# Setup loads redistributed between the two hardware DMA queues, second x tile fetched early, startup waits on the trig tables relaxed

A Trainium2 kernel in raw Bass, reviewed for correctness before it was run.

## The reference

~~~python
import numpy as np
import jax
import jax.numpy as jnp
def _softmax(x, axis=-1):
    return jax.nn.softmax(x, axis=axis)
def _gelu(x):
    return jax.nn.gelu(x, approximate=True)
def _silu(x):
    return jax.nn.silu(x)
def _sigmoid(x):
    return jax.nn.sigmoid(x)
def _layernorm(x, axis=-1, eps=1e-05):
    m = jnp.mean(x, axis=axis, keepdims=True)
    v = jnp.var(x, axis=axis, keepdims=True)
    return (x - m) / jnp.sqrt(v + eps)
def _scatter_add(tgt, idx, src, axis=0):
    return tgt.at[idx].add(src)
def _segment_sum(src, seg, n):
    return jax.ops.segment_sum(src, seg, n)
kernel_name = 'mk_xattn_ffn_d1_seqx_r4_b2c8f8'
def setup_inputs(seed: int=0):
    np.random.seed(seed)
    _w = jnp.asarray
    def _rec_inputs():
        import jax
        import jax.numpy as jnp
        _rk = jax.random.key(seed)
        x = 7.22e-05 + 1 * jax.random.normal(jax.random.fold_in(_rk, 1), (16, 128, 512), jnp.float32)
        _lenS = 128 - jax.random.randint(jax.random.fold_in(_rk, 7), (16,), 0, max(1, 128 // 4) + 1, jnp.int32)
        _lenS2 = 128 - jax.random.randint(jax.random.fold_in(_rk, 8), (16,), 0, max(1, 128 // 4) + 1, jnp.int32)
        _ctx_1024P = jax.random.normal(jax.random.fold_in(_rk, 11), (16, 16, 256), jnp.float32)
        _ctx_1024c = jax.random.dirichlet(jax.random.fold_in(_rk, 511), 0.3 * jnp.ones((16,), jnp.float32), (16, 128))
        _ctx_1024t = jnp.einsum('bsk,bkd->bsd', _ctx_1024c, _ctx_1024P)
        _ctx_1024t = _ctx_1024t * jax.lax.rsqrt(jnp.mean(jnp.square(_ctx_1024t)) + 1e-12) * 0.953939
        ctx_1024 = -1.39393e-06 + 0.999914 * (_ctx_1024t + 0.3 * jax.random.normal(jax.random.fold_in(_rk, 611), (16, 128, 256), jnp.float32))
        fside_BxSx2_0 = jax.random.uniform(jax.random.fold_in(_rk, 12), (16, 128, 2), jnp.float32, 0.0, 0.999707)
        return (x, ctx_1024, fside_BxSx2_0)
    x, ctx_1024, fside_BxSx2_0 = _rec_inputs()
    def _L0_xattn_setup():
        import jax, jax.numpy as jnp
        import numpy as np
        DIM = 512
        CTX_DIM = 256
        N_HEADS = 32
        HEAD_DIM = DIM // N_HEADS
        POS_DIM = 2
        B, N, CTXN = (2, 512, 512)
        ROPE_BASE = 10000.0
        def apply_axial_rope(x, pos):
            b, n, h, d = x.shape
            p = pos.shape[-1]
            dpa = d // p
            half = dpa // 2
            freqs = ROPE_BASE ** (-jnp.arange(half, dtype=x.dtype) / half)
            ang = pos[..., :, None] * freqs
            cos = jnp.cos(ang)[:, :, None, :, :]
            sin = jnp.sin(ang)[:, :, None, :, :]
            xr = x.reshape(b, n, h, p, half, 2)
            x1, x2 = (xr[..., 0], xr[..., 1])
            out = jnp.stack([x1 * cos - x2 * sin, x1 * sin + x2 * cos], axis=-1)
            return out.reshape(b, n, h, d)
        key = jax.random.key(seed)
        ks = jax.random.split(key, 8)
        x = jax.random.normal(ks[0], (B, N, DIM), jnp.float32)
        ctx = jax.random.normal(ks[1], (B, CTXN, CTX_DIM), jnp.float32)
        pos_map = jax.random.uniform(ks[2], (B, N, POS_DIM), jnp.float32)
        ctx_pos_map = jax.random.uniform(ks[3], (B, CTXN, POS_DIM), jnp.float32)
        Wq = jax.random.normal(ks[4], (DIM, DIM), jnp.float32) / np.sqrt(DIM)
        Wkv = jax.random.normal(ks[5], (CTX_DIM, 2 * DIM), jnp.float32) / np.sqrt(CTX_DIM)
        Wout = jax.random.normal(ks[6], (DIM, DIM), jnp.float32) / np.sqrt(DIM)
        bout = jnp.zeros((DIM,), jnp.float32)
        return {'x': x, 'ctx': ctx, 'pos_map': pos_map, 'ctx_pos_map': ctx_pos_map, 'Wq': Wq, 'Wkv': Wkv, 'Wout': Wout, 'bout': bout}
    _L0_xattn_all = _L0_xattn_setup()
    _L0_xattn_in = {k: v for k, v in _L0_xattn_all.items() if k in ('Wq', 'Wkv', 'Wout', 'bout')}
    del _L0_xattn_all
    def _L0_ffn_setup():
        import jax, jax.numpy as jnp
        import numpy as np
        N_ACTIVE = 32
        key = jax.random.key(seed)
        ks = jax.random.split(key, 6)
        B, T, D, G, GD = (4, 512, 512, 1024, 64)
        x = jax.random.normal(ks[0], (B, T, D), jnp.float32)
        Wc = jax.random.normal(ks[1], (G, D), jnp.float32) * D ** (-0.5)
        temperature = jnp.array(1.0, jnp.float32)
        genes = jax.random.normal(ks[2], (G, GD), jnp.float32) * 0.02
        Wd = jax.random.normal(ks[3], (D, GD), jnp.float32) * GD ** (-0.5)
        Wu = jax.random.normal(ks[4], (D, GD), jnp.float32) * 0.02
        norm_w = jnp.ones((D,), jnp.float32)
        scale = jnp.array(0.1, jnp.float32)
        return {'x': x, 'Wc': Wc, 'temperature': temperature, 'genes': genes, 'Wd': Wd, 'Wu': Wu, 'norm_w': norm_w, 'scale': scale}
    _L0_ffn_all = _L0_ffn_setup()
    _L0_ffn_in = {k: v for k, v in _L0_ffn_all.items() if k in ('Wc', 'temperature', 'genes', 'Wd', 'Wu', 'norm_w', 'scale')}
    del _L0_ffn_all
    return {'x': x, 'ctx_1024': ctx_1024, 'fside_BxSx2_0': fside_BxSx2_0, 'L0_xattn_Wq': _L0_xattn_in['Wq'], 'L0_xattn_Wkv': _L0_xattn_in['Wkv'], 'L0_xattn_Wout': _L0_xattn_in['Wout'], 'L0_xattn_bout': _L0_xattn_in['bout'], 'L0_ffn_Wc': _L0_ffn_in['Wc'], 'L0_ffn_temperature': _L0_ffn_in['temperature'], 'L0_ffn_genes': _L0_ffn_in['genes'], 'L0_ffn_Wd': _L0_ffn_in['Wd'], 'L0_ffn_Wu': _L0_ffn_in['Wu'], 'L0_ffn_norm_w': _L0_ffn_in['norm_w'], 'L0_ffn_scale': _L0_ffn_in['scale']}
def reference(x, ctx_1024, fside_BxSx2_0, L0_xattn_Wq, L0_xattn_Wkv, L0_xattn_Wout, L0_xattn_bout, L0_ffn_Wc, L0_ffn_temperature, L0_ffn_genes, L0_ffn_Wd, L0_ffn_Wu, L0_ffn_norm_w, L0_ffn_scale):
    import jax
    import jax.numpy as jnp
    def _L0_xattn_ref(x, ctx, pos_map, ctx_pos_map, Wq, Wkv, Wout, bout):
        import jax, jax.numpy as jnp
        import numpy as np
        DIM = 512
        CTX_DIM = 256
        N_HEADS = 32
        HEAD_DIM = DIM // N_HEADS
        POS_DIM = 2
        B, N, CTXN = (2, 512, 512)
        ROPE_BASE = 10000.0
        def apply_axial_rope(x, pos):
            b, n, h, d = x.shape
            p = pos.shape[-1]
            dpa = d // p
            half = dpa // 2
            freqs = ROPE_BASE ** (-jnp.arange(half, dtype=x.dtype) / half)
            ang = pos[..., :, None] * freqs
            cos = jnp.cos(ang)[:, :, None, :, :]
            sin = jnp.sin(ang)[:, :, None, :, :]
            xr = x.reshape(b, n, h, p, half, 2)
            x1, x2 = (xr[..., 0], xr[..., 1])
            out = jnp.stack([x1 * cos - x2 * sin, x1 * sin + x2 * cos], axis=-1)
            return out.reshape(b, n, h, d)
        b, n, _ = x.shape
        ctx_n = ctx.shape[1]
        q = (x @ Wq).reshape(b, n, N_HEADS, HEAD_DIM)
        k, v = jnp.split(ctx @ Wkv, 2, axis=-1)
        k = k.reshape(b, ctx_n, N_HEADS, HEAD_DIM)
        v = v.reshape(b, ctx_n, N_HEADS, HEAD_DIM)
        q = apply_axial_rope(q, pos_map)
        k = apply_axial_rope(k, ctx_pos_map)
        scale = 1.0 / np.sqrt(HEAD_DIM).astype(np.float32)
        logits = jnp.einsum('bqhd,bkhd->bhqk', q, k) * scale
        w = jax.nn.softmax(logits, axis=-1)
        attn = jnp.einsum('bhqk,bkhd->bqhd', w, v)
        attn = attn.reshape(b, n, N_HEADS * HEAD_DIM)
        return attn @ Wout + bout
    def _L0_ffn_ref(x, Wc, temperature, genes, Wd, Wu, norm_w, scale):
        import jax, jax.numpy as jnp
        import numpy as np
        N_ACTIVE = 32
        eps = jnp.finfo(x.dtype).eps
        xn = x * jax.lax.rsqrt(jnp.mean(x * x, axis=-1, keepdims=True) + eps) * norm_w
        logits = jnp.einsum('btd,gd->btg', xn, Wc) / jnp.clip(temperature, 0.1)
        top_vals, top_idx = jax.lax.top_k(logits, N_ACTIVE)
        expr_w = jax.nn.softmax(top_vals, axis=-1)
        expressed = jnp.einsum('btk,btkc->btc', expr_w, genes[top_idx])
        down = jnp.tanh(jnp.einsum('btc,dc->btd', expressed, Wd))
        up = jnp.einsum('btc,dc->btd', expressed, Wu)
        return down * xn * up * scale
    x = x + _L0_xattn_ref(_layernorm(x, axis=-1), ctx_1024, fside_BxSx2_0, fside_BxSx2_0, L0_xattn_Wq, L0_xattn_Wkv, L0_xattn_Wout, L0_xattn_bout)
    x = x + _L0_ffn_ref(_layernorm(x, axis=-1), L0_ffn_Wc, L0_ffn_temperature, L0_ffn_genes, L0_ffn_Wd, L0_ffn_Wu, L0_ffn_norm_w, L0_ffn_scale)
    return x
_drawn_inputs = setup_inputs
def setup_inputs(seed=0):
    import zlib
    import numpy as np
    out = dict(_drawn_inputs(seed))
    spreads = {'L0_xattn_bout': (0.0, 0.1), 'L0_ffn_norm_w': (1.0, 0.6)}
    factors = {'L0_ffn_Wc': 29.715, 'L0_ffn_genes': 28.03, 'L0_ffn_Wd': 27.683, 'L0_ffn_Wu': 27.892}
    for name, (base, spread) in spreads.items():
        noise = np.random.default_rng([zlib.crc32(name.encode()), seed]).standard_normal(out[name].shape)
        drawn = base * np.exp(spread * noise) if base else spread * noise
        out[name] = jnp.asarray(drawn.astype(out[name].dtype))
    for name, factor in factors.items():
        out[name] = (out[name] * factor).astype(out[name].dtype)
    return out
~~~

## The kernel before

This version passed the check below.

Parts that the change does not touch are left out, as marked.

~~~python
from contextlib import ExitStack
import concourse.bass as bass
from concourse import mybir
P = 128
TILES = 16
DIM, CTX = 512, 256
HEADS, HD = 32, 16
GENES, GD = 1024, 64
TOP = 32
XK, CK, GK = DIM // P, CTX // P, GENES // P
XSLOTS = 6
GROUPS = 4
GH = HEADS // GROUPS
LN_EPS = 1e-5
RMS_EPS = 2.0 ** -23
UNIT = 2048.0
REMOVED = -3.0e38
ROPE_FREQS = [10000.0 ** (-j / 4) for j in range(4)]
TWO_PI_HI, TWO_PI_LO = 6.28125, 6.283185307179586 - 6.28125
f32, f32r = mybir.dt.float32, mybir.dt.float32r
f16, i32 = mybir.dt.float16, mybir.dt.int32
ALU = mybir.AluOpType
ACT = mybir.ActivationFunctionType
def build(nc, x, ctx, pos, wq, wkv, wout, bout, wc, temp, genes, wd, wu, norm_w, scale, out):
    stack = ExitStack()
    with stack:
        def sb(name, shape, dt=f32):
            return stack.enter_context(nc.sbuf_tensor(name, shape, dt))
        def ps(name):
            return stack.enter_context(nc.psum_tensor(name, [P, 1024], f32))
        def sem(name):
            return stack.enter_context(nc.semaphore(name))
# ... lines 33 to 35 left out
        wcT_h, wcT_l = sb("wcT_h", [P, XK, GENES], f32r), sb("wcT_l", [P, XK, GENES], f32r)
        wduT_h, wduT_l = sb("wduT_h", [2 * GD, 2 * DIM], f32r), sb("wduT_l", [GD, 2 * DIM], f32r)
        genes_sb = sb("genes_sb", [P, GK, 2 * GD])
        du_raw = sb("du_raw", [P, 2, XK, 2 * GD])
        bout_sb = sb("bout_sb", [P, DIM])
        norm_sb = sb("norm_sb", [P, XK])
        wc_scale = sb("wc_scale", [P, XK])
# ... lines 43 to 46 left out
        ident16 = sb("ident16", [P, P], f16)
        pos_raw = sb("pos_raw", [TILES, 2 * P])
        cos_t, sin_t = sb("cos_t", [P, TILES * 8]), sb("sin_t", [P, TILES * 8])
        stage_a = sb("stage_a", [P, 4096])
        stage_b = sb("stage_b", [P, 6144])
        wc_raw = stage_a[:, :].rearrange("p (g d) -> p g d", d=DIM)
        wkv_raw = stage_b[:, 0:2048]
        wq_raw = stage_b[:, 2048:4096]
        wout_raw = stage_b[:, 4096:6144]
        probs = [stage_a[:, 0:1024], stage_a[:, 1024:2048]]
        gene_w = stage_a[:, 2048:3072]
# ... lines 58 to 74 left out
        yn = sb("yn", [P, DIM])
        angle = attn[:, 0:3 * TILES * 8].rearrange("p (n a) -> p n a", n=3)
        turns = yn[:, 0:TILES * 8].bitcast(i32)
        yT_h, yT_l = sb("yT_h", [P, DIM], f32r), sb("yT_l", [P, DIM], f32r)
        down = sb("down", [P, DIM])
# ... lines 80 to 91 left out
        up_factor = sb("up_factor", [P, 1])
        eT_h = sb("eT_h", [2 * GD, P], f32r)
        eT_hl = sb("eT_hl", [2 * GD, P], f32r)
        score_a, score_b, dense, gene = ps("score_a"), ps("score_b"), ps("dense"), ps("gene")
        s_wq, s_wkv, s_wout, s_wc, s_du, s_small, s_genes, s_pos = (sem(n) for n in (
            "wq_in", "wkv_in", "wout_in", "wc_in", "du_in", "small_in", "genes_in", "pos_in"))
        s_posT = sem("pos_in_psum")
        s_ident = sem("ident_ready")
        s_pool_setup = sem("pool_setup")
        s_setup = sem("dve_setup")
        s_wq_h, s_wkv_h, s_wout_h, s_duT_h = (sem(n) for n in ("wq_h_done", "wkv_h_done", "wout_h_done", "duT_h_done"))
        s_wcT = sem("wcT_in_psum")
        s_duT = sem("duT_in_psum")
        s_trig = sem("trig_ready")
        s_angle, s_scales, s_consts, s_up = (sem(n) for n in (
            "angles_ready", "scales_ready", "constants_ready", "up_weights_scaled"))
# ... lines 108 to 142 left out
        s_ntop, s_gexp, s_gw, s_ginv = (sem(n) for n in ("neg_top_done", "gene_exp_done", "gene_w_done", "inv_gene_sum_done"))
        s_wT = [sem(f"gene_wT{n}_in_psum") for n in range(2)]
        s_wTr = [sem(f"gene_wT{n}_read") for n in range(2)]
        s_upf, s_eT, s_eT_h, s_eT_l = (sem(n) for n in ("up_factor_done", "eT_in_psum", "eT_h_done", "eT_l_done"))
        s_dn, s_upp, s_tanh, s_t1, s_t2, s_y = (sem(n) for n in (
            "down_in_psum", "up_in_psum", "tanh_done", "t1_done", "t2_done", "y_done"))
        s_out = sem("out_stored")
        def slot(t):
            if isinstance(t, int):
                return x_ring[:, (t % XSLOTS) * DIM:(t % XSLOTS + 1) * DIM]
            return x_ring[:, bass.ds((t % XSLOTS) * DIM, DIM)]
        def trig(table, t):
            at = table[:, t * 8:(t + 1) * 8] if isinstance(t, int) else table[:, bass.ds(t * 8, 8)]
            return at.unsqueeze(1).broadcast_to([P, 2 * HEADS, 8])
        q_parts, k_parts = parts[:, 0:HEADS], parts[:, HEADS:2 * HEADS]
        def head_major(t, n):
            return t[:, n * DIM:(n + 1) * DIM].rearrange("p (h d) -> p h d", d=HD)
        def pair_in(n, m):
            at = n * HEADS + 2 * m
            return parts[:, at:at + 2].rearrange("p h l d -> p (h l d)")
        def rows_of(t, head):
            r = 64 * (head % 2)
            return t[r:r + 64, (head // 2) * P:(head // 2 + 1) * P]
        wcT_bank = (score_a, score_b, gene, score_a)
        score_of = [score_a, score_b, score_a, score_b]
        scoreT_of = [score_b, score_a, score_b, score_a]
        block = stack.enter_context(nc.Block())
        def last_tile(t):
            return isinstance(t, int) and t == TILES - 1
        def first(t):
            return isinstance(t, int) and t == 0
        def hold(eng):
            eng.wait_ge(s_trig, 1)
        def run(eng, begin, filling, iteration, draining):
            begin()
            for i in range(2, 5):
                filling(*(i - n if i >= n else None for n in range(5)))
            with eng.Fori(5, TILES) as i:
                iteration(i, i - 1, i - 2, i - 3, i - 4)
            for i in range(TILES, TILES + 4):
                draining(*(i - n if i - n < TILES else None for n in range(5)))
        @block.sync
        def _(sp):
            def load_x(t):
                if isinstance(t, int):
                    src = x[t]
                else:
                    src = x[bass.ds(t, 1)].rearrange("o p n -> p (o n)")
                sp.dma_start(slot(t), src).then_inc(s_x, 16)
            def load_ctx(t):
                if isinstance(t, int):
                    src = ctx[t]
                else:
                    src = ctx[bass.ds(t, 1)].rearrange("o p n -> p (o n)")
                sp.dma_start(ctx_sb[:], src).then_inc(s_ctx, 16)
            def store(t):
                sp.wait_ge(s_y, t + 1)
                if isinstance(t, int):
                    dst = out[t]
                else:
                    dst = out[bass.ds(t, 1)].rearrange("o p n -> p (o n)")
                sp.dma_start(dst, slot(t)).then_inc(s_out, 16)
            sp.dma_start(pos_raw[:], pos.rearrange("t p c -> t (p c)")).then_inc(s_pos, 16)
            load_x(0)
            load_ctx(0)
            sp.dma_start(wkv_raw, wkv.rearrange("(k p) n -> p k n", p=P)).then_inc(s_wkv, 16)
            sp.dma_start(wc_raw, wc.rearrange("(g p) d -> p g d", p=P)).then_inc(s_wc, 16)
            def next_x(t):
                loaded, stored = (t + 1) * 16, (t + 2 - XSLOTS) * 16
                sp.wait_ge(s_x, loaded)
                if not isinstance(t, int) or t >= XSLOTS:
                    sp.wait_ge(s_out, stored)
                load_x(t + 1)
            def next_ctx(t):
                sp.wait_ge(s_cT, t + 1)
                load_ctx(t + 1)
            def shift(t):
                sp.wait_ge(s_nmT_sb, t + 1)
                for n, row in enumerate((48, 49, 112, 113)):
                    sp.dma_start(qT[row:row + 1, :],
                                 neg_maxT[n * 16:(n + 1) * 16, :]).then_inc(s_shift, 16)
            def iteration(l, a, b, c, d):
                if l is not None and not (isinstance(l, int) and l == TILES - 1):
                    next_x(l)
                if a is not None and not (isinstance(a, int) and a == TILES - 1):
                    next_ctx(a)
                if b is not None:
                    shift(b)
                if d is not None:
                    store(d)
            for i in range(XSLOTS):
                iteration(*(i - n if i >= n else None for n in range(5)))
            with sp.Fori(XSLOTS, TILES - 1) as i:
                iteration(i, i - 1, i - 2, i - 3, i - 4)
            for i in range(TILES - 1, TILES + 4):
                iteration(*(i - n if i - n < TILES else None for n in range(5)))
            sp.wait_ge(s_out, TILES * 16)
        @block.gpsimd
        def _(pool):
            pool.memset(ident[:], 0.0).then_inc(s_pool_setup, 1)
            pool.wait_ge(s_pool_setup, 1)
            pool.affine_select(out=ident[:], in_=ident[:], compare_op=ALU.not_equal, fill=1.0, base=0,
                               pattern=[[-1, P]], channel_multiplier=1).then_inc(s_ident, 1)
            pool.memset(minus_half[:], -0.5).then_inc(s_pool_setup, 1)
            pool.wait_ge(s_pool_setup, 2)
            def ln1(t):
                pool.wait_ge(s_var1, t + 1)
                pool.tensor_tensor(rstd1[:], var1[:], minus_half[:], ALU.pow).then_inc(s_rstd1, 1)
            def add_bout(t):
                hold(pool)
                pool.wait_ge(s_xn, t + 1)
                pool.tensor_tensor(slot(t), slot(t), bout_sb[:], ALU.add).then_inc(s_xb, 1)
            def rope(t, n):
                def halves(m):
                    return m[:, n * DIM:(n + 1) * DIM].rearrange("p (a j) -> p a j", j=8)
                hold(pool)
                pool.wait_ge((s_q_sb, s_k_sb)[n], t + 1)
                if not first(t):
                    pool.wait_ge(s_rot[n], t)
                pool.tensor_tensor(halves(qk_cos), halves(qk_sb), trig(cos_t, t), ALU.mult).then_inc(s_cosm[n], 1)
                pool.tensor_tensor(halves(qk_sin), halves(qk_sb), trig(sin_t, t), ALU.mult).then_inc(s_sinm[n], 1)
            def rope_sum(t, n):
                c = qk_cos[:, n * DIM:(n + 1) * DIM].rearrange("p (two h j) -> p two h j", two=2, j=8)
                s = qk_sin[:, n * DIM:(n + 1) * DIM].rearrange("p (two h j) -> p two h j", two=2, j=8)
                o = turned[:, n * DIM:(n + 1) * DIM].rearrange("p (h two j) -> p h two j", two=2, j=8)
                pool.wait_ge(s_cosm[n], t + 1)
                pool.wait_ge(s_sinm[n], t + 1)
                if not first(t):
                    pool.wait_ge(s_hi[n], t)
                    pool.wait_ge(s_lo[n], t)
                pool.tensor_tensor(o[:, :, 0], c[:, 0], s[:, 1], ALU.subtract)
                pool.tensor_tensor(o[:, :, 1], c[:, 1], s[:, 0], ALU.add).then_inc(s_rot[n], 1)
            def split_lo(t, n):
                pool.wait_ge(s_rot[n], t + 1)
                pool.wait_ge(s_hi[n], t + 1)
                if not first(t):
                    pool.wait_ge(s_tr[2 * n + 1], t)
                to = (q_parts[:, :, 1], k_parts[:, :, 2])[n]
                pool.tensor_tensor(to, head_major(turned, n), (q_parts, k_parts)[n][:, :, 0],
                                   ALU.subtract).then_inc(s_lo[n], 1)
            def ln2(t):
                pool.wait_ge(s_var2, t + 1)
                if not first(t):
                    pool.wait_ge(s_normx, t)
                pool.tensor_tensor(rstd2[:], var2[:], minus_half[:], ALU.pow).then_inc(s_norm2, 1)
            def finish(t):
                hold(pool)
                pool.wait_ge(s_t2, t + 1)
                pool.tensor_tensor(slot(t), slot(t), down[:], ALU.add).then_inc(s_y, 1)
            pool.wait_ge(s_trig, 1)
            def iteration(l, a, b, c, d):
                if a is not None:
                    add_bout(a)
                    rope(a, 1)
                    rope(a, 0)
                    rope_sum(a, 0)
                    rope_sum(a, 1)
                    split_lo(a, 0)
                    split_lo(a, 1)
                if d is not None:
                    finish(d)
                if l is not None:
                    ln1(l)
                if b is not None:
                    ln2(b)
            filling = iteration
            def draining(l, a, b, c, d):
                if a is not None:
                    rope(a, 1)
                    rope(a, 0)
                    rope_sum(a, 0)
                    rope_sum(a, 1)
                    split_lo(a, 0)
                    add_bout(a)
                    split_lo(a, 1)
                if d is not None:
                    finish(d)
                if b is not None:
                    ln2(b)
            def begin():
                ln1(0)
                pool.wait_ge(s_split_q, 1)
                rope(0, 1)
                rope_sum(0, 1)
                ln1(1)
                rope(0, 0)
                rope_sum(0, 0)
                split_lo(0, 1)
                split_lo(0, 0)
                pool.wait_ge(s_small, 16 * 4)
                add_bout(0)
            run(pool, begin, filling, iteration, draining)
        @block.scalar
        def _(act):
            act.dma_start(wq_raw, wq.rearrange("(k p) n -> p k n", p=P)).then_inc(s_wq, 16)
            act.dma_start(norm_sb[:], norm_w).then_inc(s_small, 16)
            act.dma_start(knob[:, 0:1], temp.rearrange("(o n) -> o n", o=1).broadcast_to([P, 1])).then_inc(s_small, 16)
            act.dma_start(knob[:, 1:2], scale.rearrange("(o n) -> o n", o=1).broadcast_to([P, 1])).then_inc(s_small, 16)
            act.dma_start(bout_sb[:], bout.rearrange("(o n) -> o n", o=1).broadcast_to([P, DIM])).then_inc(s_small, 16)
            act.dma_start(wout_raw, wout.rearrange("(k p) n -> p k n", p=P)).then_inc(s_wout, 16)
            for half in range(2):
                cols = slice(half * GD, (half + 1) * GD)
                for n, w in enumerate((wd, wu)):
                    act.dma_start(du_raw[:, n, :, cols], w.rearrange("(k p) c -> p k c", p=P)).then_inc(s_du, 16)
                act.dma_start(genes_sb[:, :, cols], genes.rearrange("(g p) c -> p g c", p=P)).then_inc(s_genes, 16)
            act.wait_ge(s_angle, 1)
            nc.scalar.activation(sin_t[:], angle[:, 0], ACT.Sin)
            nc.scalar.activation(cos_t[:], angle[:, 1], ACT.Sin).then_inc(s_trig, 1)
            act.wait_ge(s_wkv, 16)
            for k in range(CK):
                raw = wkv_raw[:, k * 1024:(k + 1) * 1024]
                nc.scalar.activation(wkv_h[:, k, 0:DIM].rearrange("p (two a) -> p two a", two=2),
                                     raw[:, 0:DIM].rearrange("p (a two) -> p two a", two=2), ACT.Copy)
                last = nc.scalar.activation(wkv_h[:, k, DIM:1024], raw[:, DIM:1024], ACT.Copy)
            last.then_inc(s_wkv_h, 1)
            act.wait_ge(s_wq, 16)
            for k in range(XK):
                last = nc.scalar.activation(
                    wq_h[:, k].rearrange("p (two a) -> p two a", two=2),
                    wq_raw[:, k * DIM:(k + 1) * DIM].rearrange("p (a two) -> p two a", two=2),
                    ACT.Copy, scale=0.25)
            last.then_inc(s_wq_h, 1)
            def wout_hi():
                act.wait_ge(s_wout, 16)
                nc.scalar.activation(wout_h[:].rearrange("p k n -> p (k n)"), wout_raw,
                                     ACT.Copy).then_inc(s_wout_h, 1)
            def wcT_hi(k):
                act.wait_ge(s_scales, 1)
                act.wait_ge(s_wcT, k + 1)
                nc.scalar.activation(wcT_h[:, k], wcT_bank[k][:], ACT.Copy,
                                     scale=wc_scale[:, k:k + 1]).then_inc(s_wcT_h, 1)
            def duT_hi():
                act.wait_ge(s_duT, 1)
                nc.scalar.activation(wduT_h[:], score_b[:], ACT.Copy).then_inc(s_duT_h, 1)
            def ctx_hi(t):
                act.wait_ge(s_cT, t + 1)
                if not first(t):
                    act.wait_ge(s_v, t)
                nc.scalar.activation(cT_h[:], dense[:, 512:512 + CTX], ACT.Copy).then_inc(s_cT_h, 1)
            def x_hi(t):
                act.wait_ge(s_xT, t + 1)
                if not first(t):
                    act.wait_ge(s_q, t)
                nc.scalar.activation(xT_h[:], dense[:, 0:DIM], ACT.Copy).then_inc(s_xT_h, 1)
            def read_q(t):
                act.wait_ge(s_q, t + 1)
                if not first(t):
                    act.wait_ge(s_cosm[0], t)
                    act.wait_ge(s_sinm[0], t)
                nc.scalar.activation(qk_sb[:, 0:DIM], dense[:, 0:DIM], ACT.Copy).then_inc(s_q_sb, 1)
            def read_k(t):
                act.wait_ge(s_k, t + 1)
                if not first(t):
                    act.wait_ge(s_cosm[1], t)
                    act.wait_ge(s_sinm[1], t)
                nc.scalar.activation(qk_sb[:, DIM:2 * DIM], dense[:, 512:1024], ACT.Copy).then_inc(s_k_sb, 1)
            def read_v(t):
                act.wait_ge(s_v, t + 1)
                if not first(t):
                    act.wait_ge(s_av[3], t)
                nc.scalar.activation(v_ext[:, :, 0:HD], score_b[:, 0:DIM].rearrange("p (h d) -> p h d", d=HD),
                                     ACT.Copy).then_inc(s_v_sb, 1)
            def split_hi(t, n):
                act.wait_ge(s_rot[n], t + 1)
                if not first(t):
                    act.wait_ge(s_tr[2 * n + 1], t)
                to = (q_parts[:, :, 0:3:2], k_parts[:, :, 0:2])[n]
                nc.scalar.activation(to, head_major(turned, n).unsqueeze(2).broadcast_to([P, HEADS, 2, HD]),
                                     ACT.Copy).then_inc(s_hi[n], 1)
            def read_qkT(t, n):
                act.wait_ge(s_tr[n], t + 1)
# ... lines 414 to 575 left out
                read_q(0)
                read_v(0)
                wcT_hi(0)
                split_hi(0, 1)
                wcT_hi(1)
                wcT_hi(2)
                split_hi(0, 0)
                wcT_hi(3)
                duT_hi()
                for n in range(4):
                    read_qkT(0, n)
            run(act, begin, filling, iteration, draining)
        @block.vector
        def _(dve):
            steps = [0]
            def step(instruction):
                instruction.then_inc(s_setup, 1)
                steps[0] += 1
                dve.wait_ge(s_setup, steps[0])
            dve.wait_ge(s_posT, 1)
            by_freq = angle[:, 0].rearrange("p (t c j) -> p t c j", c=2, j=4)
            for j, freq in enumerate(ROPE_FREQS):
                last = nc.vector.tensor_scalar(by_freq[:, :, :, j],
                                               dense[:, 0:2 * TILES].rearrange("p (c t o) -> p (t o) c", c=2, o=1),
                                               freq, None, ALU.mult)
            step(last)
            step(nc.vector.tensor_scalar(turns, angle[:, 0], 1.0 / (TWO_PI_HI + TWO_PI_LO), None, ALU.mult))
            step(nc.vector.scalar_tensor_tensor(angle[:, 0], turns, -TWO_PI_HI, angle[:, 0], ALU.mult, ALU.add))
            step(nc.vector.scalar_tensor_tensor(angle[:, 0], turns, -TWO_PI_LO, angle[:, 0], ALU.mult, ALU.add))
            step(nc.vector.tensor_scalar(angle[:, 0], angle[:, 0], 3.1415925, -3.1415925, ALU.min, ALU.max))
            step(nc.vector.tensor_scalar(angle[:, 2], angle[:, 0], -1.0, None, ALU.mult))
            step(nc.vector.tensor_tensor(angle[:, 1], angle[:, 0], angle[:, 2], ALU.max))
            nc.vector.tensor_scalar(angle[:, 1], angle[:, 1], -1.0, 1.5707963, ALU.mult, ALU.add).then_inc(s_angle, 1)
            dve.wait_ge(s_ident, 1)
            nc.vector.tensor_copy(ident16[:], ident[:])
            nc.vector.memset(v_ext[:, :, HD:32], 0.0)
            nc.vector.memset(neg_max[:], 0.0)
            step(nc.vector.memset(parts[:, :, 3], 0.0))
            nc.vector.memset(k_parts[:, :, 3, 0:2], UNIT)
            nc.vector.memset(v_ext[:, :, HD:HD + 1], 1.0).then_inc(s_consts, 1)
            def scales():
                dve.wait_ge(s_small, 16 * 4)
                step(nc.vector.tensor_scalar(knob[:, 2:3], knob[:, 0:1], 0.1, None, ALU.max))
                step(nc.vector.reciprocal(knob[:, 2:3], knob[:, 2:3]))
                nc.vector.tensor_scalar(wc_scale[:], norm_sb[:], knob[:, 2:3], None, ALU.mult).then_inc(s_scales, 1)
                step(nc.vector.tensor_scalar(up_scale[:], norm_sb[:], knob[:, 1:2], None, ALU.mult))
            def scale_up():
                dve.wait_ge(s_du, 64)
                nc.vector.tensor_tensor(du_raw[:, 1], du_raw[:, 1],
                                        up_scale[:].unsqueeze(2).broadcast_to([P, XK, 2 * GD]),
                                        ALU.mult).then_inc(s_up, 1)
            def wout_lo():
                dve.wait_ge(s_wout_h, 1)
                nc.vector.tensor_tensor(wout_l[:].rearrange("p k n -> p (k n)"), wout_raw,
                                        wout_h[:].rearrange("p k n -> p (k n)").bitcast(f32),
                                        ALU.subtract).then_inc(s_split_out, 1)
            def wcT_lo(k):
                dve.wait_ge(s_wcT_h, k + 1)
                nc.vector.scalar_tensor_tensor(wcT_l[:, k], wcT_bank[k][:], wc_scale[:, k:k + 1],
                                               wcT_h[:, k].bitcast(f32), ALU.mult,
                                               ALU.subtract).then_inc(s_split_wcT, 1)
            def duT_lo():
                dve.wait_ge(s_duT_h, 1)
                nc.vector.tensor_tensor(wduT_l[:], score_b[0:GD, :], wduT_h[0:GD].bitcast(f32),
                                        ALU.subtract).then_inc(s_split_duT, 1)
            def norm1_stats(t):
                hold(dve)
                dve.wait_ge(s_x, (t + 1) * 16)
                nc.vector.bn_stats(bn1[:], slot(t)).then_inc(s_bn1, 1)
                hold(dve)
                dve.wait_ge(s_bn1, t + 1)
                nc.vector.bn_aggr(mv1[:], bn1[:]).then_inc(s_mv1, 1)
                dve.wait_ge(s_mv1, t + 1)
                nc.vector.tensor_scalar(var1[:], mv1[:, 1:2], LN_EPS, None, ALU.add).then_inc(s_var1, 1)
            def norm1_apply(t):
                dve.wait_ge(s_rstd1, t + 1)
                if not first(t):
                    dve.wait_ge(s_xT, t)
                nc.vector.tensor_scalar(xn[:], slot(t), mv1[:, 0:1], rstd1[:], ALU.subtract,
                                        ALU.mult).then_inc(s_xn, 1)
            def ctx_lo(t):
                dve.wait_ge(s_cT_h, t + 1)
                nc.vector.tensor_tensor(cT_l[:], dense[:, 512:512 + CTX], cT_h[:].bitcast(f32),
                                        ALU.subtract).then_inc(s_cT_l, 1)
            def x_lo(t):
                dve.wait_ge(s_xT_h, t + 1)
                nc.vector.tensor_tensor(xT_l[:], dense[:, 0:DIM], xT_h[:].bitcast(f32),
                                        ALU.subtract).then_inc(s_xT_l, 1)
            def group_max(t, g):
                dve.wait_ge(s_sc[g], t + 1)
                if g == 0 and not first(t):
                    dve.wait_ge(s_nml, t)
                nc.vector.tensor_reduce(row_max[:].rearrange("p (odd m) -> p odd m", odd=2)[:, :, 4 * g:4 * g + 4],
                                        score_of[g][:].rearrange("p (odd m k) -> p odd m k", odd=2, k=P),
                                        mybir.AxisListType.X, ALU.max).then_inc(s_mx[g], 1)
            def negate_max(t):
                high, low = (neg_max[:, 0:2 * HEADS].rearrange("p (odd l m) -> p l odd m", odd=2, l=2)[:, l]
                             for l in range(2))
                maxima = row_max[:].rearrange("p (odd m) -> p odd m", odd=2)
                for g in range(GROUPS):
                    dve.wait_ge(s_mx[g], t + 1)
                if not first(t):
                    dve.wait_ge(s_nmT, t)
                nc.vector.tensor_scalar(high, maxima, -1.0 / UNIT, None, ALU.mult).then_inc(s_nmh, 1)
                dve.wait_ge(s_nmh, t + 1)
                nc.vector.scalar_tensor_tensor(low, maxima, -1.0 / UNIT, high, ALU.mult, ALU.subtract).then_inc(s_nml, 1)
            def normalise(t):
                o = score_b[:].rearrange("p (h e) -> p h e", e=32)
                dve.wait_ge(s_o, t + 1)
                nc.vector.reciprocal(inv_sum[:].unsqueeze(2), o[:, :, HD:HD + 1]).then_inc(s_inv, 1)
                dve.wait_ge(s_inv, t + 1)
                if not first(t):
                    dve.wait_ge(s_aT, t)
                nc.vector.tensor_tensor(attn[:].rearrange("p (h d) -> p h d", d=HD), o[:, :, 0:HD],
                                        inv_sum[:].unsqueeze(2).broadcast_to([P, HEADS, HD]),
                                        ALU.mult).then_inc(s_attn, 1)
            def attn_lo(t):
                dve.wait_ge(s_aT_h, t + 1)
                nc.vector.tensor_tensor(aT_l[:], gene[:, 0:DIM], aT_h[:].bitcast(f32),
                                        ALU.subtract).then_inc(s_aT_l, 1)
            def residual(t):
                dve.wait_ge(s_proj, t + 1)
                dve.wait_ge(s_xb, t + 1)
                nc.vector.tensor_tensor(slot(t), gene[:, 512:1024], slot(t), ALU.add).then_inc(s_x1, 1)
            def norm2_stats(t):
                hold(dve)
                dve.wait_ge(s_x1, t + 1)
                nc.vector.bn_stats(bn2[:], slot(t)).then_inc(s_bn2, 1)
                hold(dve)
                dve.wait_ge(s_bn2, t + 1)
                nc.vector.bn_aggr(mv2[:], bn2[:]).then_inc(s_mv2, 1)
                dve.wait_ge(s_mv2, t + 1)
                nc.vector.tensor_scalar(var2[:], mv2[:, 1:2], 1.0 + RMS_EPS, RMS_EPS * LN_EPS, ALU.mult,
                                        ALU.add).then_inc(s_var2, 1)
            def norm2_apply(t):
                dve.wait_ge(s_norm2, t + 1)
# ... lines 712 to 725 left out
            def find_top(t, n):
                hold(dve)
                if n == 0:
                    dve.wait_ge(s_lgr[0], t + 1)
# ... lines 730 to 735 left out
            def remove_top(t, n):
                hold(dve)
                dve.wait_ge(s_top[n], t + 1)
                if n == 0 and not first(t):
                    dve.wait_ge(s_gw, t)
                nc.vector.match_replace(rest, top[:, 8 * n:8 * n + 8], logit if n == 0 else rest,
# ... lines 742 to 761 left out
            def e_lo(t):
                dve.wait_ge(s_eT_h, t + 1)
                if not first(t):
                    dve.wait_ge(s_upp, t)
                nc.vector.tensor_copy(eT_hl[0:GD], eT_h[0:GD].bitcast(f32))
                nc.vector.tensor_tensor(eT_hl[GD:2 * GD], gene[GD:2 * GD, 0:P],
                                        eT_h[GD:2 * GD].bitcast(f32), ALU.subtract).then_inc(s_eT_l, 1)
            def combine(t):
                dve.wait_ge(s_tanh, t + 1)
# ... lines 771 to 905 left out
        def _(pe):
            pe.wait_ge(s_ident, 1)
            pe.wait_ge(s_pos, 16)
            for c in range(2):
                last = nc.tensor.transpose(dense[:, c * TILES:(c + 1) * TILES], pos_raw[:, c:2 * P:2],
                                           ident[0:TILES, 0:TILES])
            last.then_inc(s_posT, 1)
            def wcT(k):
# ... lines 914 to 919 left out
            def duT():
                pe.wait_ge(s_up, 1)
                pe.wait_ge(s_split_wcT, 2)
                for n in range(2):
                    for k in range(XK):
                        last = nc.tensor.transpose(score_b[:, n * DIM + k * P:n * DIM + (k + 1) * P],
                                                   du_raw[:, n, k], ident[:])
                last.then_inc(s_duT, 1)
            def three_pass(out, xs, ws, chunks):
# ... lines 929 to 968 left out
            def transpose_qk(t, n):
# ... lines 970 to 979 left out
                else:
# ... lines 981 to 983 left out
                    pe.wait_ge(s_trr[n - 2], t + 1)
                half = dense[:, (n % 2) * 512:(n % 2 + 1) * 512].bitcast(f16)
                for m in range(8):
                    last = nc.tensor.transpose(half[:, m * P:(m + 1) * P],
                                               pair_in(n // 2, (n % 2) * 8 + m), ident16[:])
                last.then_inc(s_tr[n], 1)
# ... lines 990 to 1020 left out
            def values(t, g):
                if g == 0:
                    pe.wait_ge(s_v_sb, t + 1)
                    if not last_tile(t):
                        pe.wait_ge(s_q_sb, t + 2)
                elif g == 2 and not last_tile(t):
                    pe.wait_ge(s_k_sb, t + 2)
                pe.wait_ge(s_ex[g], t + 1)
                for r in range(GH):
                    head = g * GH + r
                    rows = slice(32 * (r % 4), 32 * (r % 4) + 32)
                    at = (2 * g + r // 4) * P
                    slot_at = ((r % 2) * 4 + r // 2) * P
# ... lines 1034 to 1043 left out
            def transpose_attn(t):
                pe.wait_ge(s_attn, t + 1)
                if not isinstance(t, int) or t >= 2:
                    pe.wait_ge(s_tanh, t - 1)
                for k in range(XK):
                    last = nc.tensor.transpose(gene[:, k * P:(k + 1) * P], attn[:, k * P:(k + 1) * P], ident[:])
                last.then_inc(s_aT, 1)
            def project_out(t):
                pe.wait_ge(s_aT_h, t + 1)
                pe.wait_ge(s_aT_l, t + 1)
                if not isinstance(t, int) or t >= 2:
                    pe.wait_ge(s_t2, t - 1)
                three_pass(gene[:, 512:1024], (aT_h, aT_l), (columns(wout_h, 0), columns(wout_l, 0)),
# ... lines 1057 to 1077 left out
            def express(t):
                pe.wait_ge(s_wTr[0], t + 1)
                pe.wait_ge(s_wTr[1], t + 1)
                for g in range(GK):
                    last = nc.tensor.matmul(gene[:, 0:P], genes_sb[:, g], gene_wT[:, g * P:(g + 1) * P],
                                            start=(g == 0), stop=(g == GK - 1))
                last.then_inc(s_eT, 1)
            def down_up(t):
                pe.wait_ge(s_eT_h, t + 1)
                pe.wait_ge(s_eT_l, t + 1)
                for n, done in enumerate((s_dn, s_upp)):
                    cols = slice(n * DIM, (n + 1) * DIM)
                    nc.tensor.matmul(gene[:, cols], eT_hl[:], wduT_h[:, cols], start=True, stop=False)
                    nc.tensor.matmul(gene[:, cols], eT_h[0:GD], wduT_l[:, cols], start=False,
                                     stop=True).then_inc(done, 1)
            def iteration(l, a, b, c, d):
# ... lines 1094 to 1207 left out
            def begin():
# ... lines 1209 to 1222 left out
                for n in range(4):
                    transpose_qk(0, n)
                pe.wait_ge(s_genes, 32)
                pe.wait_ge(s_split_out, 1)
                pe.wait_ge(s_split_wcT, 4)
                pe.wait_ge(s_split_duT, 1)
            run(pe, begin, filling, iteration, draining)
NAMES = ['x', 'ctx_1024', 'fside_BxSx2_0', 'L0_xattn_Wq', 'L0_xattn_Wkv', 'L0_xattn_Wout', 'L0_xattn_bout',
         'L0_ffn_Wc', 'L0_ffn_temperature', 'L0_ffn_genes', 'L0_ffn_Wd', 'L0_ffn_Wu', 'L0_ffn_norm_w',
         'L0_ffn_scale']
def kernel(**inputs):
# ... lines 1234 to 1238 left out
    for name in NAMES:
        a = np.ascontiguousarray(inputs[name])
        a = a.reshape(a.shape or (1,))
        if name == 'L0_ffn_norm_w':
            a = np.ascontiguousarray(a.reshape(XK, P).T)
        arrays[name + "_dram"] = a
        args.append(nc.dram_tensor(name + "_dram", a.shape, mybir.dt.from_np(a.dtype), kind="ExternalInput").ap())
    out = nc.dram_tensor("out_dram", (TILES, P, DIM), f32, kind="ExternalOutput").ap()
# ... lines 1247 to 1250 left out
~~~

## The change

The change shortens the start of the kernel. The scalar queue keeps only the loads its own setup needs first, and `bout`, `wout`, `wd`, `wu` and `genes` move to the sync queue. The second x tile is fetched along with the first group of loads, so `next_x(0)` is skipped. The first layernorm statistics and the Pool engine's first `pow` no longer wait for the sine and cosine tables, since neither reads them.

~~~diff
--- before.py
+++ after.py
@@ -205,9 +205,19 @@
             sp.dma_start(pos_raw[:], pos.rearrange("t p c -> t (p c)")).then_inc(s_pos, 16)
             load_x(0)
             load_ctx(0)
             sp.dma_start(wkv_raw, wkv.rearrange("(k p) n -> p k n", p=P)).then_inc(s_wkv, 16)
+            load_x(1)
             sp.dma_start(wc_raw, wc.rearrange("(g p) d -> p g d", p=P)).then_inc(s_wc, 16)
+            sp.dma_start(bout_sb[:], bout.rearrange("(o n) -> o n", o=1).broadcast_to([P, DIM])).then_inc(s_small, 16)
+            sp.dma_start(wout_raw, wout.rearrange("(k p) n -> p k n", p=P)).then_inc(s_wout, 16)
+            for n, w in enumerate((wd, wu)):
+                for half in range(2):
+                    sp.dma_start(du_raw[:, n, :, half * GD:(half + 1) * GD],
+                                 w.rearrange("(k p) c -> p k c", p=P)).then_inc(s_du, 16)
+            for half in range(2):
+                sp.dma_start(genes_sb[:, :, half * GD:(half + 1) * GD],
+                             genes.rearrange("(g p) c -> p g c", p=P)).then_inc(s_genes, 16)
             def next_x(t):
                 loaded, stored = (t + 1) * 16, (t + 2 - XSLOTS) * 16
                 sp.wait_ge(s_x, loaded)
                 if not isinstance(t, int) or t >= XSLOTS:
@@ -221,9 +231,9 @@
                 for n, row in enumerate((48, 49, 112, 113)):
                     sp.dma_start(qT[row:row + 1, :],
                                  neg_maxT[n * 16:(n + 1) * 16, :]).then_inc(s_shift, 16)
             def iteration(l, a, b, c, d):
-                if l is not None and not (isinstance(l, int) and l == TILES - 1):
+                if l is not None and not (isinstance(l, int) and (l == 0 or l == TILES - 1)):
                     next_x(l)
                 if a is not None and not (isinstance(a, int) and a == TILES - 1):
                     next_ctx(a)
                 if b is not None:
@@ -288,9 +298,8 @@
             def finish(t):
                 hold(pool)
                 pool.wait_ge(s_t2, t + 1)
                 pool.tensor_tensor(slot(t), slot(t), down[:], ALU.add).then_inc(s_y, 1)
-            pool.wait_ge(s_trig, 1)
             def iteration(l, a, b, c, d):
                 if a is not None:
                     add_bout(a)
                     rope(a, 1)
@@ -337,15 +346,8 @@
             act.dma_start(wq_raw, wq.rearrange("(k p) n -> p k n", p=P)).then_inc(s_wq, 16)
             act.dma_start(norm_sb[:], norm_w).then_inc(s_small, 16)
             act.dma_start(knob[:, 0:1], temp.rearrange("(o n) -> o n", o=1).broadcast_to([P, 1])).then_inc(s_small, 16)
             act.dma_start(knob[:, 1:2], scale.rearrange("(o n) -> o n", o=1).broadcast_to([P, 1])).then_inc(s_small, 16)
-            act.dma_start(bout_sb[:], bout.rearrange("(o n) -> o n", o=1).broadcast_to([P, DIM])).then_inc(s_small, 16)
-            act.dma_start(wout_raw, wout.rearrange("(k p) n -> p k n", p=P)).then_inc(s_wout, 16)
-            for half in range(2):
-                cols = slice(half * GD, (half + 1) * GD)
-                for n, w in enumerate((wd, wu)):
-                    act.dma_start(du_raw[:, n, :, cols], w.rearrange("(k p) c -> p k c", p=P)).then_inc(s_du, 16)
-                act.dma_start(genes_sb[:, :, cols], genes.rearrange("(g p) c -> p g c", p=P)).then_inc(s_genes, 16)
             act.wait_ge(s_angle, 1)
             nc.scalar.activation(sin_t[:], angle[:, 0], ACT.Sin)
             nc.scalar.activation(cos_t[:], angle[:, 1], ACT.Sin).then_inc(s_trig, 1)
             act.wait_ge(s_wkv, 16)
@@ -638,12 +640,12 @@
                 dve.wait_ge(s_duT_h, 1)
                 nc.vector.tensor_tensor(wduT_l[:], score_b[0:GD, :], wduT_h[0:GD].bitcast(f32),
                                         ALU.subtract).then_inc(s_split_duT, 1)
             def norm1_stats(t):
-                hold(dve)
+                dve.wait_ge(s_ident, 1)
                 dve.wait_ge(s_x, (t + 1) * 16)
                 nc.vector.bn_stats(bn1[:], slot(t)).then_inc(s_bn1, 1)
-                hold(dve)
+                dve.wait_ge(s_ident, 1)
                 dve.wait_ge(s_bn1, t + 1)
                 nc.vector.bn_aggr(mv1[:], bn1[:]).then_inc(s_mv1, 1)
                 dve.wait_ge(s_mv1, t + 1)
                 nc.vector.tensor_scalar(var1[:], mv1[:, 1:2], LN_EPS, None, ALU.add).then_inc(s_var1, 1)
~~~

## The check

The check is the build for the chip, then a run in the instruction-level simulator with its race detector on. The run must end, and the outputs must be finite and agree with the reference within bounds. The ways it can end:

A. it passes
B. a data race: two accesses to the same memory (SBUF, PSUM or DRAM) that nothing orders, a PSUM bank conflict among them
C. a semaphore race: a wait that different increments can meet, or an increment or clear that is not ordered with a wait and can change what the wait sees
D. deadlock or hang: instructions wait on each other for ever, whether the build finds the cycle, the simulator stops, or the run times out
E. NaN or inf turns up in an output or on the way
F. wrong values: finite, but they differ from the reference by more than the check allows
G. a read of memory that was never written or still holds another tile's data, or an access out of bounds
H. the build refuses the kernel: no space, an operand or instruction that the hardware rules do not allow, or a check of the builder such as low-precision accumulation
I. the chip stops the program with an error

## The review, before the run

**x loads and `s_x` (least trusted).** Before, at most one x load was in flight. `next_x(t)` did `sp.wait_ge(s_x, loaded)` with `loaded = (t + 1) * 16` before `load_x(t + 1)`. Now the sync stream issues pos, `load_x(0)`, `load_ctx(0)`, wkv and `load_x(1)` with no wait between them. Both x loads do `.then_inc(s_x, 16)`.

The consumer is `norm1_stats(0)`: `dve.wait_ge(s_x, (t + 1) * 16)`, that is 16, followed by `bn_stats(bn1[:], slot(0))`. While that wait is pending, 32 increments can arrive from two unordered transfers. The two can supply a mixture, with columns 0:512 of `x_ring` not fully landed.

The Trainium skill's page "DMA: Bandwidth & Descriptors" says that DMAs on one issuing queue do not complete in FIFO order. It warns of exactly this count on a semaphore shared by two transfers in flight. Issue order on `sp` therefore does not close it.

Nothing else orders `load_x(0)` before the read. The replaced `hold(dve)` was a wait on `s_trig`, which said nothing about x, and `s_ident` says nothing about it either. A detector of ambiguous waits should object to the wait for 16. If it looked only at memory, it would report `slot(0)` instead.

From tile 1 on the count is sound. `norm1_stats(1)` needs 32, both loads. `next_x(1)` waits for 32 before `load_x(2)`, and single flight resumes. Skipping `l == 0` neither loses nor repeats a load.

**Other shared DMA semaphores.**
- `s_small`: three loads from `act` and one from `sp`. The visible waits are `16 * 4`, the full total, so arrival order is irrelevant.
- `s_du`: four loads, wait 64. `s_genes`: two loads, wait 32. `s_wout`: one load, wait 16. All are safe.
- `s_out`: within the ring, `next_x` waits for `(l - 4) * 16` before `store(l - 4)`. The tail waits only for the full 256. Unchanged.
- `s_ctx`: one load at a time, gated by `s_cT`.

**Moved loads.** The destination slices of `du_raw`, `genes_sb`, `bout_sb` and `wout_raw` are the same as before, with only the loop nesting swapped. Shapes still match `[P, XK, GD]` and `[P, GK, GD]`. The consumers still wait on the same semaphores.

**Relaxed `s_trig` waits.**
- Pool: `ln1(0)` needs `var1` (`s_var1`) and `minus_half` (`s_pool_setup` 2). `rope` and `add_bout` still call `hold(pool)` before they touch tables or slots.
- DVE: `bn1`, `mv1` and `var1` do not use the tables. `angle` aliases `attn`. `normalise(0)` overwrites `attn` only after `s_o`, whose chain runs back through rope and so `s_trig`; the sine reads are finished by then. `turns` in `yn` is used only by DVE.
- `dense` bank 0: DVE reads the transposed positions in a `step` that waits for completion, before any `s_xn` that could release x transposes into it.

**Deadlock.** Waits were only weakened or removed. The new DMA issues wait on nothing, and `s_ident` comes from Pool's early setup. No cycle appears.

**Numerics, build and uninitialised reads.** No arithmetic, dtype or allocation changes. With ordinary timing load 0 probably lands first and the values would be right, so a race report is likelier than wrong values.

Chances: A 12%, B 8%, C 74%, D 2%, E 0.5%, F 1%, G 1.5%, H 0.5%, I 0.5%.

Forecast: C

## The result

The version failed with a semaphore race.

~~~text
SemaphoreRace: DVE (I-1056) waits for semaphore $129 x_loaded >= 16, which can be met by SP (I-53) (incremented it to 16) and also by SP (I-56) (incremented it to 32): on hardware the wait may pass after either.
~~~

## The repair

A later version passed the same check. Against the failing version:

~~~diff
--- before.py
+++ after.py
@@ -200,18 +200,19 @@
                 if isinstance(t, int):
                     dst = out[t]
                 else:
                     dst = out[bass.ds(t, 1)].rearrange("o p n -> p (o n)")
                 sp.dma_start(dst, slot(t)).then_inc(s_out, 16)
             sp.dma_start(pos_raw[:], pos.rearrange("t p c -> t (p c)")).then_inc(s_pos, 16)
             load_x(0)
             load_ctx(0)
             sp.dma_start(wkv_raw, wkv.rearrange("(k p) n -> p k n", p=P)).then_inc(s_wkv, 16)
+            sp.wait_ge(s_x, 16)
             load_x(1)
             sp.dma_start(wc_raw, wc.rearrange("(g p) d -> p g d", p=P)).then_inc(s_wc, 16)
             sp.dma_start(bout_sb[:], bout.rearrange("(o n) -> o n", o=1).broadcast_to([P, DIM])).then_inc(s_small, 16)
             sp.dma_start(wout_raw, wout.rearrange("(k p) n -> p k n", p=P)).then_inc(s_wout, 16)
             for n, w in enumerate((wd, wu)):
                 for half in range(2):
                     sp.dma_start(du_raw[:, n, :, half * GD:(half + 1) * GD],
                                  w.rearrange("(k p) c -> p k c", p=P)).then_inc(s_du, 16)
             for half in range(2):
~~~

## Why

**The fault.** The change adds `load_x(1)` to the opening loads of the sync engine. Its prologue becomes pos, `load_x(0)`, `load_ctx(0)`, the `wkv` load, `load_x(1)`, with no wait among them. Both x loads end in `.then_inc(s_x, 16)`, so two transfers that count on one semaphore are in flight together.

**The wait it breaks.** On the vector engine `norm1_stats(t)` does `dve.wait_ge(s_x, (t + 1) * 16)`. For t = 0 the threshold is 16, and `bn_stats(bn1[:], slot(0))` follows. The wait is meant to say that tile 0 has landed. With both loads outstanding the semaphore can reach 16 with some of the increments coming from tile 1's load, while some of tile 0's have not arrived.

**The message.** It names `x_loaded >= 16`, met by SP (I-53), which brings the count to 16, and by SP (I-56), which brings it to 32. Counted in issue order from `load_x(0)`, the ctx load and the `wkv` load come between, and `load_x(1)` is third after it. That agrees with 53 and 56. The DVE waiter is the t = 0 wait of `norm1_stats`, since (0 + 1) * 16 = 16. The call itself lies in left-out lines.

**Why the earlier version passed.** There `load_x(1)` was issued only by `next_x(0)`, after `sp.wait_ge(s_x, loaded)` with `loaded` = 16. Tile 1's increments could not begin until tile 0's sixteen had arrived. The change skipped `next_x` for `l == 0` and so dropped that wait along with the load it guarded.

**The repair.** One line is added, `sp.wait_ge(s_x, 16)`, directly before `load_x(1)`. At that point only load 0 has counted on `s_x`, so 16 means that load 0 is complete, and load 1 then raises the count from 16 to 32. The first increments that can satisfy the DVE's wait are now always load 0's. This is a cure, not a silencing: it restores one x load in flight at a time, the rule that `next_x` keeps from tile 1 on (`next_x(1)` waits for 32). The price is that the sync engine waits for tile 0 before it issues load 1 and every load behind it in the prologue.

**What has nothing to do with it.** The repaired version still has the moved `bout`, `wout`, `du_raw` and `genes_sb` loads, the removed `pool.wait_ge(s_trig, 1)` and the `s_ident` waits in `norm1_stats`, and it passed. So none of these fails the check. Skipping `next_x(0)` also stays and is harmless once the wait stands in the prologue.

**Not settled.** The run stopped at the ambiguity, so it does not show whether `slot(0)` was ever read early or what the outputs would have been. A separate semaphore for the early load, with the later counts on `s_x` adjusted, might allow both loads in flight, which the repair does not (not run).

## On a chip

Yes, it could do harm: `bn_stats` could read part of `slot(0)` before tile 0 has landed, giving wrong statistics for that tile and no error. This rests on the Trainium skill's page "DMA: Bandwidth & Descriptors", which says that DMAs from one issuing engine need not complete in order and reports stale reads on trn2 when two DMAs in flight shared a semaphore. How often it would happen with these two loads is not shown.

## The review in hindsight

The review was right in cause and letter. The deciding step was the comparison of loads in flight before and after: "Before, at most one x load was in flight", against five issues now "with no wait between them". It then set the DVE's threshold of 16 against the 32 increments that could arrive, and refused to take issue order on `sp` as completion order.

It also asked whether anything else ordered `load_x(0)` before the read, and ruled out both the removed `hold(dve)` and the new `s_ident` wait.

Its clearance of the moved loads and the relaxed `s_trig` waits is borne out by the repaired version, which keeps them all and passes. Its remark that load 0 "probably lands first" is a guess about timing. The simulator's message counts load 0 first, but no run on a chip is shown. The review used the guess to rank a race report above wrong values; the race itself does not depend on it.

## What to carry to other kernels

When a DMA is moved earlier as a prefetch, look at which wait used to stand before its issue and whether that wait moved with it. For each DMA semaphore, count the transfers that can be in flight at once: if there is more than one, a wait for less than their full total does not say which has landed. Wait for the earlier transfer before issuing the next, or use one semaphore per transfer in flight. This ambiguity does not arise where a consumer waits for the whole sum of all that is issued on the semaphore, as the printed waits on `s_small` for `16 * 4` do here.
